# A change to a kernel

A Trainium2 kernel in raw Bass for eight cores. Each change is traced through the code before it is run; then its result is given, and at the end why.

## The inputs

From the reference program:

~~~python
kernel_name = 'mk_hybrid_d1_jaxref_1024_564f90'
~~~

The reference program's inputs, by name, type and shape, before any split over the cores:

~~~text
L0_attn_a_x: float32 [8, 4096, 1024]
L0_attn_a_Wq: float32 [2048, 1024]
L0_attn_a_Wkv_down: float32 [64, 1024]
L0_attn_a_Wk_up: float32 [2048, 64]
L0_attn_a_Wv_up: float32 [2048, 64]
L0_attn_a_Wo: float32 [1024, 2048]
L0_attn_b_q_w: float32 [1024, 1024]
L0_attn_b_q_b: float32 [1024]
L0_attn_b_k_w: float32 [1024, 1024]
L0_attn_b_k_b: float32 [1024]
L0_attn_b_v_w: float32 [1024, 1024]
L0_attn_b_v_b: float32 [1024]
L0_attn_b_out_w: float32 [1024, 1024]
L0_attn_b_out_b: float32 [1024]
L0_attn_b_proj: float32 [256, 64]
L0_attn_b_gamma: float32 [1024]
L0_attn_b_beta: float32 [1024]
L0_ffn_router_indices: int32 [2048, 2]
L0_ffn_routing_weights: float32 [2048, 8]
L0_ffn_gate_up_proj: float32 [8, 1024, 2048]
L0_ffn_gate_up_proj_bias: float32 [8, 2048]
L0_ffn_down_proj: float32 [8, 1024, 1024]
L0_ffn_down_proj_bias: float32 [8, 1024]
~~~

## The kernel

This version passes the check below. Parts that the changes do not touch are left out, as marked.

~~~python
import numpy as np
from contextlib import ExitStack
import concourse.bass as bass
import concourse.mybir as mybir
from concourse.bass_utils import run_bass_kernel_spmd
F32 = mybir.dt.float32
F16 = mybir.dt.float16
I32 = mybir.dt.int32
AX = mybir.AxisListType.X
AF = mybir.ActivationFunctionType
OP = mybir.AluOpType
NCORES = 8
T = 4096
D = 1024
NT = T // 128
# ... lines 16 to 18 left out
LN_EPS = 1e-5
# ... lines 20 to 22 left out
def build_routing(router_indices, routing_weights):
# ... lines 24 to 39 left out
    GT = len(rows) // 128
# ... lines 41 to 44 left out
    return dict(GT=GT, groups=groups, idx=np.ascontiguousarray(np.concatenate([gidx, didx], axis=1)),
                wtok=np.ascontiguousarray(wtok))
def build_program(rt):
    nc = bass.Bass("TRN2", target_bir_lowering=False)
    GT, groups = rt["GT"], rt["groups"]
# ... lines 50 to 70 left out
    dsc = lambda n, sh, dt=F32: nc.dram_tensor(n, sh, dt, kind="Internal").ap()
    xres = dsc("xres", [T, D])
# ... lines 73 to 78 left out
    with es:
        A1 = es.enter_context(nc.sbuf_tensor("A1", [128, 32768], F16))
        A2 = es.enter_context(nc.sbuf_tensor("A2", [128, 24576], F16))
        A3 = es.enter_context(nc.sbuf_tensor("A3", [128, 40960], F16))
        id_sb = es.enter_context(nc.sbuf_tensor("id_sb", [128, 128], F16))
        tri_sb = es.enter_context(nc.sbuf_tensor("tri_sb", [128, 128], F16))
        A4 = es.enter_context(nc.sbuf_tensor("A4", [128, 6656], F16))
# ... lines 86 to 91 left out
        wtk = es.enter_context(nc.sbuf_tensor("wtk", [128, 32], F32))
        st_a = es.enter_context(nc.sbuf_tensor("st_a", [128, 2 * 4 * 12], F32))
# ... lines 94 to 100 left out
        def v1(ar, c0, cols):
            return ar.ap()[:, c0:c0 + cols]
        def vf(ar, c0, cols_f32):
            return ar.ap().bitcast(F32)[:, c0 // 2:c0 // 2 + cols_f32]
# ... lines 105 to 112 left out
        xb_n = [v1(A2, 18432 + i * 1024, 1024) for i in range(4)] + \
               [v1(A3, 36864 + i * 1024, 1024) for i in range(4)]
        xt_n = [vf(A3, i * 2048, 1024) for i in range(8)]
        wq_stage = [v1(A3, 16384 + i * 1024, 1024) for i in range(16)]
        wo_stage = [v1(A3, i * 2048, 2048) for i in range(8)]
        woT = [v1(A3, 16384 + i * 1024, 1024) for i in range(8)]
        xr_n = [vf(A1, i * 2048, 1024) for i in range(4)]
        qab = [[v1(A4, 2560 + i * 2048 + j * 512, 512) for j in range(4)] for i in range(2)]
# ... lines 121 to 128 stand in the diff
        stf = [vf(A1, 24704 + j * 520, 260) for j in range(8)]
        st16b = [v1(A1, 28864 + j * 260, 260) for j in range(8)]
        st16r = [v1(A1, 30944 + i * 260, 260) for i in range(2)]
        att = [v1(A1, 31984, 512), v1(A4, 2048, 512)]
        MVB = vf(A1, 32496, 64)
        RSB = vf(A1, 32624, 32)
# ... lines 135 to 140 stand in the diff
        vwB = [v1(A2, c * 1024, 1024) for c in range(8)]
        owB = [v1(A2, 8192 + c * 1024, 1024) for c in range(8)]
        gmrf = vf(A2, 16384, 1024)
        btrf = vf(A2, 18432, 1024)
        obrf = vf(A2, 20480, 1024)
        atmB = v1(A2, 22528, 1024)
# ... lines 147 to 154 left out
        xiB = [vf(A3, 32768 + i * 2048, 1024) for i in range(2)]
        xoB = [vf(A3, 36864, 1024), vf(A3, 38912, 1024), xiB[1]]
        xnB = [v1(A4, i * 1024, 1024) for i in range(2)]
        RB = [vf(A4, 2560 + i * 2048, 1024) for i in range(2)]
        vbx = v1(A4, 4608, 1024)
        W1S = [v1(A1, 0, 16384), v1(A3, 16384, 16384)]
        W2S = [v1(A2, 8192 + i * 8192, 8192) for i in range(2)]
        b2S = [vf(A2, 4096 + i * 2048, 1024) for i in range(2)]
        xgS = [v1(A2, i * 1024, 1024) for i in range(4)] + [v1(A4, i * 1024, 1024) for i in range(2)]
# ... lines 164 to 171 stand in the diff
        sS = [vf(A1, 29824 + i * 1280, 640) for i in range(2)]
        sems = {}
        def S(name):
            if name not in sems:
                sems[name] = es.enter_context(nc.semaphore(name))
            return sems[name]
        pstage = vf(A1, 32256, 256)
# ... lines 179 to 185 stand in the diff
        NPAIR = A_HEADS // 2
        NIT = NPAIR * 8
# ... lines 188 to 190 left out
        FILL = []
        for _it in range(NIT + 1):
# ... lines 193 to 199 left out
            if 4 <= _it < NIT:
                _f += [("o", _it - 4, _h) for _h in range(2)]
            if _it == NIT:
                _f += [("o", _i, _h) for _i in range(NT - 4, NT) for _h in range(2)]
            FILL.append(_f)
        FG = [x for f in FILL for x in f]
# ... lines 206 to 214 stand in the diff
        NSLOT = 64
        NCH = NSLOT + 8
        TAIL = NSLOT - 8
        def has_x(s):
            return s % 2 == 0 and (s + 10) // 2 < NT
# ... lines 220 to 226 stand in the diff
                BF += [("at", _s)]
                BG += [("t", _s)]
            if _s + 2 < NSLOT:
                BG += [("q", _s + 2)]
            if 1 <= _s <= NSLOT:
                BG += [("a", _s - 1)]
# ... lines 233 to 238 left out
            if has_x(_s):
                BG += [("x", (_s + 10) // 2)]
            if _s + 1 < NSLOT:
                BF += [("f", 6 * (_s + 1) + _i) for _i in range(6)]
        BG_AT = {u: n for n, u in enumerate(BG)}
        BF_AT = {u: n for n, u in enumerate(BF)}
# ... lines 245 to 252 stand in the diff
            v.tensor_scalar(tt.bitcast(I32), vv.bitcast(I32), 1, None, OP.arith_shift_right).then_inc(S(sem), 1)
            v.wait_ge(S(sem), m + 1)
            v.tensor_scalar(yy.bitcast(I32), tt.bitcast(I32), -1, RSQRT_SEED, OP.mult, OP.add
                            ).then_inc(S(sem), 1)
            v.wait_ge(S(sem), m + 2)
            for r in range(3):
                v.tensor_tensor(tt, yy, yy, OP.mult).then_inc(S(sem), 1)
                v.wait_ge(S(sem), m + 3 * r + 3)
                v.scalar_tensor_tensor(tt, tt, -0.5, vv, OP.mult, OP.mult).then_inc(S(sem), 1)
                v.wait_ge(S(sem), m + 3 * r + 4)
                if r < 2:
                    v.scalar_tensor_tensor(yy, tt, 1.5, yy, OP.add, OP.mult).then_inc(S(sem), 1)
                    v.wait_ge(S(sem), m + 3 * r + 5)
        def dve_ln_rows(v, n, src, dst):
# ... lines 267 to 270 left out
            v.bn_aggr(mvR, bnR).then_inc(S("r_ag"), 1)
            v.wait_ge(S("r_ag"), n + 1)
            v.tensor_scalar(vvB, mvR[:, 1:2], LN_EPS, None, OP.add).then_inc(S("r_vv"), 1)
            v.wait_ge(S("r_vv"), n + 1)
            dve_rsqrt(v, "r_nr", 10 * n, vvB, yyB, ttB)
            v.scalar_tensor_tensor(rsR, ttB, 1.5, yyB, OP.add, OP.mult).then_inc(S("r_rs"), 1)
            v.wait_ge(S("r_rs"), n + 1)
            v.tensor_scalar(dst, src, mvR[:, 0:1], rsR, OP.subtract, OP.mult).then_inc(S("r_xn"), 1)
# ... lines 279 to 292 left out
        def gp_rows_ready(g, p):
# ... lines 294 to 297 left out
            if p == 1:
                g.wait_ge(S("b_v"), 2 * NT)
        def gp_rows_in(g, p, u0, u1):
            for u in range(u0, min(u1, GT)):
                if u >= NX:
                    g.wait_ge(S("f_tr"), p * GT + u - NX + 1)
                g.indirect_dma_start(xgS[u % NX], None, xnd, bass.IndirectOffsetOnAxis(idxT.ap()[:, u:u + 1], 0)
                                     ).then_inc(S(f"d_gx{u % NX}"), 16)
        def gp_rows_out(g, p):
            g.wait_ge(S("f_up"), (p + 1) * NJ)
            for q in range(4):
                g.wait_ge(S(f"d_ds{q}"), 16 * (p + 1) * n_of(q, 4, GT))
            for q in range(32):
                if q >= 8:
                    g.wait_ge(S("f_cb"), p * 16 + (q - 8) // 2 + 1)
                g.indirect_dma_start(dgS[q % 8], None, Dd,
                                     bass.IndirectOffsetOnAxis(idxT.ap()[:, GT + q:GT + q + 1], 0)
                                     ).then_inc(S(f"d_dg{q % 8}"), 16)
        def gp_program(g):
# ... lines 317 to 323 left out
            g.wait_ge(S("xb"), NT)
# ... lines 325 to 328 left out
            for e in range(N_EXP):
                if e >= 2:
                    g.wait_ge(S(f"d_cast{e % 2}"), 96 * (e // 2))
                for dst, src, parts in ((W1c, W1p, 4), (W2c, W2, 2)):
                    rows = D // parts
                    for q in range(parts):
                        if n > 0:
                            g.wait_ge(S("pv2"), 7 * n)
# ... lines 337 to 339 left out
            for i, w in enumerate((qw, kw, vw, ow)):
                for q in range(2):
                    g.wait_ge(S("pv2"), 7 * n)
# ... lines 343 to 348 left out
            def root(vv, c0, c1, n):
                yy, tt = yyP[:, c0:c1], ttP[:, c0:c1]
# ... lines 351 to 353 left out
                for r in range(3):
                    g.tensor_tensor(tt, yy, yy, OP.mult).then_inc(S("p_nr"), 1)
                    g.wait_ge(S("p_nr"), 12 * n + 4 * r + 2)
                    g.tensor_tensor(tt, tt, vv, OP.mult).then_inc(S("p_nr"), 1)
                    g.wait_ge(S("p_nr"), 12 * n + 4 * r + 3)
                    g.tensor_scalar(tt, tt, -0.5, 1.5, OP.mult, OP.add).then_inc(S("p_nr"), 1)
                    g.wait_ge(S("p_nr"), 12 * n + 4 * r + 4)
                    if r < 2:
                        g.tensor_tensor(yy, yy, tt, OP.mult).then_inc(S("p_nr"), 1)
                        g.wait_ge(S("p_nr"), 12 * n + 4 * r + 5)
# ... lines 364 to 370 stand in the diff
                                ).then_inc(S("b_pa"), 1)
                g.wait_ge(S("b_pa"), i + 1)
                g.tensor_tensor(r, r, obrf, OP.add).then_inc(S("b_pb"), 1)
                g.tensor_tensor(x, x, btrf, OP.add).then_inc(S("b_pr"), 1)
            g.wait_ge(S("b_obf"), 2)
            n, nv = 0, 0
            for s in range(1, NCH + 1):
# ... lines 378 to 380 left out
                if s % 2 == 1:
# ... lines 382 to 388 left out
                    for i in lanes:
                        if i == 0:
                            g.wait_ge(S("b_agi"), xin + 1)
                            g.tensor_scalar(vvP[:, 0:1], MVB[:, 2 * xin + 1:2 * xin + 2], LN_EPS, None, OP.add
                                            ).then_inc(S("p_vv"), 1)
                        else:
                            g.wait_ge(S("b_ago"), xout + 1)
                            g.tensor_scalar(vvP[:, 1:2], mvO[:, 1:2], LN2_EPS, None, OP.add).then_inc(S("p_vv"), 1)
# ... lines 397 to 400 left out
                    if xin is not None:
                        g.tensor_tensor(RSB[:, xin:xin + 1], yyP[:, 0:1], ttP[:, 0:1], OP.mult).then_inc(S("b_rs"), 1)
                    if xout is not None:
                        if xout > 0:
                            g.wait_ge(S("b_fin"), xout)
                        g.tensor_tensor(rsO, yyP[:, 1:2], ttP[:, 1:2], OP.mult).then_inc(S("b_ro"), 1)
                elif s >= 10 and (s - 10) // 2 < 16:
# ... lines 408 to 414 stand in the diff
                    root(vvP[:, 0:1], 0, 1, n)
                    n += 1
                    g.wait_ge(S("r_xn"), 16 + k)
                    g.tensor_tensor(rsR, yyP[:, 0:1], ttP[:, 0:1], OP.mult).then_inc(S("r_rs"), 1)
            gp_rows_in(g, 1, NX, GT)
            gp_rows_out(g, 1)
        def sp_w1(s, p, g, q):
            sl, e = (g + 1) % 2, groups[g][0]
            s.wait_ge(S(f"d_cast{e % 2}"), 96 * (e // 2 + 1))
            if g >= 2:
                s.wait_ge(S("f_up"), p * NJ + 8 * (g - 1))
            s.dma_start(out=W1S[sl].rearrange("p (k w) -> p k w", k=8)[:, 2 * q:2 * q + 2, :],
                        in_=W1c.rearrange("(a p) w -> a p w", p=128)[
                            groups[g][0] * 8 + 2 * q:groups[g][0] * 8 + 2 * q + 2, :, :].transpose([1, 0, 2])
                        ).then_inc(S(f"d_w1{sl}"), 16)
# ... lines 430 to 446 left out
        def sp_bw_in(s):
# ... lines 448 to 451 left out
            s.wait_ge(S("f_tr"), GT)
# ... lines 453 to 461 left out
        def sp_xc(s, p, i):
            if i >= 8:
                s.wait_ge(S(f"d_cs{i % 8}"), 16 * (p * 2 + 1))
            s.dma_start(out=xcS[i % 8], in_=xres[i * 128:(i + 1) * 128, :]).then_inc(S(f"d_xc{i % 8}"), 16)
        def sp_ffn(s, p):
            for g, (e, tile0, tiles, n, base) in enumerate(groups):
                if g + 2 < NGRP:
                    for q in range(4):
                        sp_w1(s, p, g + 2, q)
                elif g + 1 == NGRP:
# ... lines 472 to 478 stand in the diff
                    s.wait_ge(S("f_dev"), p * ND + 2 * u + 2)
                    s.dma_start(out=Dd[base + tt * 128:base + tt * 128 + m, :], in_=dsS[u % 4][0:m, :]).then_inc(S(f"d_ds{u % 4}"), 16)
                if g + 2 < NGRP:
                    sp_w2(s, p, g + 2)
# ... lines 483 to 505 stand in the diff
                             (wtk.ap()[:, :], wtok_in)):
                s.dma_start(out=dst, in_=src).then_inc(S("d_const"), 16)
            s.dma_start(out=pstage, in_=proj4).then_inc(S("d_const"), 16)
            for i in range(NT):
# ... lines 510 to 513 left out
            for i in range(NT + 3):
                if i < NT:
                    if i >= 4:
# ... lines 517 to 533 stand in the diff
                    s.wait_ge(S("fil_ev"), FG_AT[("o", k, 1)] + 1)
                    s.dma_start(out=xres[k * 128:(k + 1) * 128, :], in_=xr_n[k % 4]).then_inc(S(f"d_st{k % 4}"), 16)
                    if k < 16:
                        s.wait_ge(S("r_xn"), k + 1)
                        s.dma_start(out=xnd[k * 128:(k + 1) * 128, :], in_=xnB[k % 2]).then_inc(S(f"d_xn{k % 2}"), 16)
# ... lines 539 to 542 left out
            if NGRP > 1:
                for q in range(2):
                    sp_w1(s, 0, 1, q)
                sp_w2(s, 0, 1)
            sp_ffn(s, 0)
            def xo_in(i):
                if i >= 3:
# ... lines 550 to 560 stand in the diff
                if sl % 2 == 0:
                    i, k = (sl + 12) // 2, (sl - 10) // 2
                    if i < NT:
                        sp_xi(s, i)
# ... lines 565 to 568 left out
                elif sl >= 11:
                    k = (sl - 11) // 2
                    if k < 16:
                        s.wait_ge(S("r_xn"), 16 + k + 1)
                        s.dma_start(out=xnd[k * 128:(k + 1) * 128, :], in_=xnB[1]).then_inc(S(f"d_xn{k % 2}"), 16)
# ... lines 574 to 586 left out
                if sl == NSLOT + 3:
                    s.wait_ge(S("b_v"), 2 * NT)
                    for g in range(min(2, NGRP)):
                        sp_b2(s, 1, g)
                if sl == NCH - 1:
                    s.wait_ge(S("b_o"), 2 * NT)
# ... lines 593 to 595 left out
            for q in range(3):
                s.wait_ge(S(f"d_bst{q}"), 16 * n_of(q, 3, NT))
# ... lines 598 to 619 left out
        def b_pair(t, use):
            n = BF_AT[use]
            if n >= 2:
                kind, i = BF[n - 2]
                if kind == "at":
                    t.wait_ge(S("b_atm"), i + 1)
                else:
                    t.wait_ge(S("b_exp"), i + 1)
            return scp[n % 2].ap()
        def pe_b_x(t, i):
# ... lines 630 to 636 stand in the diff
            t.wait_ge(S("b_xev"), i + 1)
            bank = b_bank(t, ("v", n))
            xt = XTB[(i // 4) % 2]
# ... lines 640 to 740 left out
        def pe_b_tr(t, s):
            t.wait_ge(S("b_att"), 2 * s + 2)
            bank = b_bank(t, ("a", s)).bitcast(F16)
            for c in range(4):
                tr = t.transpose(bank[:, c * 128:(c + 1) * 128], att[s % 2][:, c * 128:(c + 1) * 128], id_sb.ap())
            tr.then_inc(S("b_tr"), 1)
# ... lines 747 to 756 left out
        def pe_ffn_rows_in(t, p, g):
            for u in range(groups[g][1], groups[g][1] + groups[g][2]):
                t.wait_ge(S(f"d_gx{u % NX}"), 16 * (p * n_of(u % NX, NX, GT) + u // NX + 1))
                if p * GT + u >= 2:
                    t.wait_ge(S("f_tev"), p * GT + u - 1)
                bank = pv[2 + u % 2].ap().bitcast(F16)
                for c in range(8):
                    tr = t.transpose(bank[:, c * 128:(c + 1) * 128], xgS[u % NX][:, c * 128:(c + 1) * 128],
                                     id_sb.ap())
                tr.then_inc(S("f_tr"), 1)
        def pe_ffn(t, p):
            for g, (e, tile0, tiles, n, base) in enumerate(groups):
                sl, w = (g + 1) % 2, (n + 1) // 2
                t.wait_ge(S(f"d_w1{sl}"), 64 * (p * n_of((sl + 1) % 2, 2, NGRP) + g // 2 + 1))
                t.wait_ge(S("f_tev"), p * GT + tile0 + tiles)
# ... lines 772 to 787 left out
                t.wait_ge(S(f"d_w2{g % 2}"), 16 * (p * n_of(g % 2, 2, NGRP) + g // 2 + 1))
                t.wait_ge(S("f_i"), p * NJ + 8 * (g + 1))
                if p == 1 and g == 0:
                    t.wait_ge(S("b_res"), 2 * NT)
# ... lines 792 to 802 left out
        def pe_b(t):
            t.wait_ge(S("d_bv"), 32)
            for i in range(4):
# ... lines 806 to 812 stand in the diff
                    pe_b_qk(t, s, w)
            t.wait_ge(S("d_bow"), 16)
            t.wait_ge(S("b_vbx"), 1)
            for half in range(2):
                bank = b_bank(t, ("b", half))
                for kc in range(8):
                    mm = t.matmul(bank, vbx[:, kc * 128:(kc + 1) * 128], owB[kc][:, half * 512:(half + 1) * 512],
                                  start=(kc == 0), stop=(kc == 7))
# ... lines 821 to 828 stand in the diff
                    pe_b_ato(t, s)
                if proj:
# ... lines 831 to 861 left out
        def pe_program(t):
# ... lines 863 to 866 left out
            for c in range(8):
                tr = t.transpose(bank[:, c * 64:(c + 1) * 64], kvst[0:64, c * 128:(c + 1) * 128],
                                 id_sb.ap()[0:64, 0:64])
            tr.then_inc(S("ptn"), 1)
            u += 1
            def rows_in(g, u):
                for q in range(4):
                    t.wait_ge(S("xb"), g * 4 + q + 1)
                    bank = ptn_fill(t, u)
                    for c in range(8):
                        tr = t.transpose(bank[:, c * 128:(c + 1) * 128],
                                         xb_n[(g * 4 + q) % 8][:, c * 128:(c + 1) * 128], id_sb.ap())
                    tr.then_inc(S("ptn"), 1)
# ... lines 880 to 888 left out
            def latent_rows(g, u):
                t.wait_ge(S("pre_a"), g + 1 + (8 if g > 3 else 0) + NPAIR * min(max(g - 4, 0), 2))
                bank = ptn_fill(t, u)
                for q in range(4):
                    kt = g * 4 + q
                    tr = t.transpose(bank[:, q * 64:(q + 1) * 64], latT2[0:64, kt * 128:(kt + 1) * 128],
                                     id_sb.ap()[0:64, 0:64])
                tr.then_inc(S("ptn"), 1)
# ... lines 897 to 929 left out
            def scores(x):
                it, kt = x // NT, x % NT
# ... lines 932 to 942 left out
            def piece(group, i):
                kind, a, b = group
                n = FG_AT[group]
                bank = pv[2 + n % 2].ap()
                if i == 0 and n >= 2:
                    t.wait_ge(S("fil_ev"), n - 1)
                if kind == "q":
                    mm = t.matmul(bank, GTh[i][:, b * 128:(b + 1) * 128], XT[a][i], start=(i == 0), stop=(i == 7))
                elif kind == "w":
                    t.wait_ge(S("d_wo"), 128)
                    for rr in range(8):
                        mm = t.transpose(bank.bitcast(F16)[:, rr * 128:(rr + 1) * 128],
                                         wo_stage[rr][:, a * 128:(a + 1) * 128], id_sb.ap())
                elif kind == "m":
                    hh, m = i // 2, i % 2
                    c = (a * 2 + hh) * 2 + m
                    if i == 0:
                        t.wait_ge(S("fil_ev"), FG_AT[("w", 4 * a + 3, 0)] + 1)
                    mm = t.matmul(bank[hh * 64:(hh + 1) * 64, :], vust[:, c * 64:(c + 1) * 64],
                                  woT[c % 8][:, b * 512:(b + 1) * 512], start=(m == 0), stop=(m == 1))
                else:
                    qb = a // 4
                    if i == 0:
                        t.wait_ge(S("ao"), 2 * NPAIR * (qb + 1))
                        t.wait_ge(S("fil_ev"), FG_AT[("m", NPAIR - 1, 1)] + 1)
                    mm = t.matmul(bank, aoT[qb % 2][i][:, (a % 4) * 128:(a % 4 + 1) * 128],
                                  MP[i][:, b * 512:(b + 1) * 512], start=(i == 0), stop=(i == NPAIR - 1))
                if i == PIECES[kind] - 1:
                    mm.then_inc(S("fil"), 1)
            scores(0)
            scores(1)
            for it in range(NIT):
                todo = [(x, i) for x in FILL[it] for i in range(PIECES[x[0]])]
                at = fill_at(it)
                for kt in range(NT):
# ... lines 978 to 983 stand in the diff
                        t.wait_ge(S("raw0"), it)
                    t.matmul(pv[0].ap(), latN[:, kt * 192 + 64:kt * 192 + 192], ex[:, 0:512],
                             start=(kt == 0), stop=(kt == NT - 1))
                    if kt == 0 and it >= 1:
                        t.wait_ge(S("raw1"), it)
                    mm = t.matmul(pv[1].ap(), latN[:, kt * 192:kt * 192 + 128], ex[:, 512:1024],
# ... lines 990 to 996 stand in the diff
            t.wait_ge(S("f_tev"), groups[0][2])
            for group in FILL[NIT]:
                for i in range(PIECES[group[0]]):
                    piece(group, i)
# ... lines 1001 to 1005 left out
        def act_ffn(a, p):
            def rows_in(g):
                if g >= 2:
                    a.wait_ge(S("f_up"), p * NJ + 8 * (g - 1))
                for tt in range(groups[g][2]):
                    u = groups[g][1] + tt
                    a.wait_ge(S("f_tr"), p * GT + u + 1)
# ... lines 1013 to 1027 left out
        def act_b_x(a, i):
            b = i // 4
            a.wait_ge(S("b_xt"), i + 1)
            if b >= 2:
                a.wait_ge(S("b_qk"), 16 * (b - 1))
                a.wait_ge(S("b_v"), 8 * (b - 1))
            a.copy(XTB[b % 2].rearrange("p (k w) -> p k w", k=8)[:, :, (i % 4) * 128:(i % 4 + 1) * 128],
                   pv[BG_AT[("x", i)] % 2].ap().bitcast(F16).rearrange("p (k w) -> p k w", k=8)
                   ).then_inc(S("b_xev"), 1)
# ... lines 1037 to 1082 left out
        def act_b_tr(a, s):
            b, j = s // 8, s % 8
            a.wait_ge(S("b_tr"), s + 1)
            if b >= 2:
                a.wait_ge(S("b_o"), 8 * (b - 1))
# ... lines 1088 to 1105 stand in the diff
                    act_b_ato(a, s)
                if 1 <= s <= NSLOT:
                    act_b_state(a, s - 1, 1)
# ... lines 1109 to 1114 stand in the diff
                    act_b_state(a, s, 0)
                if proj:
                    act_b_sq(a, s + 2, 0)
                if feat:
                    act_b_exp(a, s + 1, 2)
                if proj:
# ... lines 1121 to 1126 stand in the diff
                    act_b_exp(a, s + 1, 4)
                if has_x(s):
                    act_b_x(a, (s + 10) // 2)
                if feat:
                    act_b_exp(a, s + 1, 5)
        def act_program(a):
# ... lines 1133 to 1177 left out
            for x in range(NIT * NT):
                a.wait_ge(S("score"), x + 1)
                if x >= 6:
                    a.wait_ge(S("pv2"), (x - 6) // 2 + 1)
# ... lines 1182 to 1185 left out
        def dve_ffn(v, p):
            v.wait_ge(S("d_b1"), 16 * (p + 1))
            for g, (e, tile0, tiles, n, base) in enumerate(groups):
# ... lines 1189 to 1191 left out
                for j in range(9):
                    q = p * NJ + 8 * g + j
                    if j < 8:
# ... lines 1195 to 1198 left out
                        v.tensor_scalar(gS[q % 2][:, 0:2 * w].rearrange("p (x w) -> p x w", x=2),
                                        scp[0].ap().rearrange("p (x w) -> p x w", x=2)[:, :, 0:w],
                                        b1c[:, bg:bg + 1], 7.0, OP.add, OP.min).then_inc(S("f_g"), 1)
                        v.wait_ge(S("f_up"), q + 1)
                        v.tensor_scalar(uS[q % 2][:, 0:2 * w].rearrange("p (x w) -> p x w", x=2),
                                        scp[1].ap().rearrange("p (x w) -> p x w", x=2)[:, :, 0:w],
                                        b1c[:, bu:bu + 1], 7.0, OP.add, OP.min).then_inc(S("f_u"), 1)
                    if j > 0:
                        v.wait_ge(S("f_s"), q)
                        z = sS[(q - 1) % 2][:, 0:2 * w]
                        v.tensor_tensor(z, gS[(q - 1) % 2][:, 0:2 * w], z, OP.mult).then_inc(S("f_t"), 1)
                    if j < 8:
                        y = uS[q % 2][:, 0:2 * w]
                        v.wait_ge(S("f_u"), q + 1)
                        v.tensor_scalar(y, y, -7.0, 1.0, OP.max, OP.add).then_inc(S("f_c"), 1)
                    if j > 0:
                        v.wait_ge(S("f_t"), q)
                        v.wait_ge(S("f_c"), q)
                        v.tensor_tensor(ITT[g % 2][:, (j - 1) * 640:(j - 1) * 640 + 2 * w], uS[(q - 1) % 2][:, 0:2 * w],
                                        z, OP.mult).then_inc(S("f_i"), 1)
                    if p == 1 and g == 0:
                        dve_b_slot(v, NSLOT + 1 + j)
                v.wait_ge(S(f"d_b2{g % 2}"), 16 * (p * n_of(g % 2, 2, NGRP) + g // 2 + 1))
                for tt in range(tiles):
                    u, m = tile0 + tt, min(128, n - tt * 128)
                    if u >= 4:
                        v.wait_ge(S(f"d_ds{u % 4}"), 16 * (p * n_of(u % 4, 4, GT) + u // 4))
                    for half in range(2):
# ... lines 1227 to 1242 stand in the diff
            op.then_inc(S(sem), 1)
# ... lines 1244 to 1270 stand in the diff
            v.scalar_tensor_tensor(r, r, mvO[:, 0:1], gmrf, OP.subtract, OP.mult).then_inc(S("b_gm"), 1)
        def dve_b_final(v, i):
# ... lines 1273 to 1276 left out
            v.scalar_tensor_tensor(x, r, rsO, x, OP.mult, OP.add).then_inc(S("b_fin"), 1)
# ... lines 1278 to 1280 left out
        def dve_b_rows_out(v, i):
            v.wait_ge(S("r_rs"), 16 + i + 1)
            v.wait_ge(S(f"d_xn{(i + 1) % 2}"), 16 * (8 + (i + 1) // 2))
            v.tensor_scalar(xnB[1], xoB[i % 3], mvR[:, 0:1], rsR, OP.subtract, OP.mult).then_inc(S("r_xn"), 1)
        def dve_b_lin(v, s, w):
# ... lines 1286 to 1288 left out
            v.tensor_scalar(linB[s % 2][w], pv[BG_AT[("qk"[w], s)] % 2].ap(), 0.125,
                            (qb8, kb8)[w].ap()[:, s % 8:s % 8 + 1], OP.mult, OP.add).then_inc(S("b_lin"), 1)
        def dve_b_mask(v, s):
# ... lines 1292 to 1294 left out
            v.tensor_tensor(atmB.rearrange("p (x w) -> p x w", x=8),
                            scp[BF_AT[("at", s)] % 2].ap().rearrange("p (x w) -> p x w", x=8),
                            tri_sb.ap().unsqueeze(1).to_broadcast([128, 8, 128]), OP.mult).then_inc(S("b_atm"), 1)
        def dve_b_sum(v, s, p):
# ... lines 1299 to 1306 left out
            v.tensor_tensor(stf[j], pv[3].ap()[:, 0:260], stf[j], OP.add).then_inc(S("b_st"), 1)
# ... lines 1308 to 1318 left out
        def dve_b_res(v, n):
# ... lines 1320 to 1323 left out
            v.tensor_tensor(r, pv[BG_AT[("o", n)] % 2].ap(), r, OP.add).then_inc(S("b_res"), 1)
        def dve_b_slot(v, s):
# ... lines 1326 to 1354 left out
                dve_b_rows(v, done)
            if live:
# ... lines 1357 to 1375 stand in the diff
            for half in range(2):
# ... lines 1377 to 1385 stand in the diff
            v.tensor_copy(projT2.ap()[:, :], pstage).then_inc(S("pre"), 1)
            v.memset(neghalf.ap()[:, :], -0.5).then_inc(S("pre"), 1)
# ... lines 1388 to 1431 left out
            def pv_out(it):
                v.wait_ge(S("pv2"), (it + 1) * (NT // 2))
                if it > 0:
                    v.wait_ge(S("ao"), 2 * it)
                v.tensor_copy(raw[0], pv[0].ap()).then_inc(S("raw0"), 1)
                v.tensor_copy(raw[1], pv[1].ap()).then_inc(S("raw1"), 1)
            def divide(it):
                j, qb = it % NPAIR, it // NPAIR
                v.wait_ge(S("raw0"), it + 1)
                v.reciprocal(rec[0:64, :], raw[0][64:128, :]).then_inc(S("a_rcp"), 1)
                v.wait_ge(S("raw1"), it + 1)
                v.reciprocal(rec[64:128, :], raw[1][0:64, :]).then_inc(S("a_rcp"), 1)
                v.wait_ge(S("a_rcp"), 2 * (it + 1))
                for hh in range(2):
                    r0 = hh * 64
                    v.tensor_tensor(aoT[qb % 2][j][r0:r0 + 64, :], raw[hh][r0:r0 + 64, :],
                                    rec[r0:r0 + 64, :], OP.mult).then_inc(S("ao"), 1)
# ... lines 1449 to 1536 left out
~~~

## The check

Each version is built for the chip and then run in the instruction-level simulator with its race detector on. The run must end, and the outputs must be finite and agree with the reference within bounds. A version can fail by a data race, a semaphore race, a deadlock, NaN or inf, wrong values, a read of memory that it has not written, or a refusal by the build. The simulator fills memory that was never written with NaN and refuses most reads of bytes that still belong to an earlier tile. The race detector takes semaphore waits and drains, with what follows from them, as order. Queue order serves between TensorE's matmuls and transposes, except in the row-tile case below; on another engine it does not order a compute instruction's write after an earlier compute instruction's read, whatever the distance. It also counts as data races, when nothing orders them, two engines on one PSUM bank and 32-partition quadrant, reads included; two matmuls from different row tiles of one tiling mode into one bank and quadrant; and two Pool instructions in which different Q7 cores both read or both write the same 16 partitions, the cores being counted from each operand's start partition. A wait on an engine's compute instruction covers its earlier compute instructions. Most reads of SBUF or PSUM bytes last written under another tensor's name are refused, padding included.

## Change 1, to the kernel above

~~~diff
--- before.py
+++ after.py
@@ -121,8 +121,8 @@
         aoT = [[v1(A2, 17408 + i * 2048 + j * 512, 512) for j in range(4)] for i in range(2)]
         latT2 = v1(A3, 32768, 4096)
         expS = [v1(A3, 36864 + i * 1024, 1024) for i in range(4)] + [v1(A2, 21504 + i * 1024, 1024) for i in range(2)]
-        rec = vf(A3, 24576, 512)
-        raw = [vf(A3, 25600 + i * 1024, 512) for i in range(2)]
+        rec = vf(A2, 23552, 512)
+        raw = [vf(A2, 8192, 512), vf(A2, 15360, 512)]
         XTB = [v1(A1, i * 4096, 4096) for i in range(2)]
         vB = [v1(A1, 8192 + i * 4160, 4160) for i in range(2)]
         aTB = [v1(A1, 16512 + i * 4096, 4096) for i in range(2)]
@@ -135,6 +135,8 @@
         bnI, bnO, bnR = [st_a.ap()[:, i:i + 12] for i in (0, 12, 24)]
         mvO, mvR = [st_a.ap()[:, i:i + 2] for i in (36, 38)]
         vvB, yyB, ttB = [st_a.ap()[:, i:i + 1] for i in (40, 41, 42)]
+        vvF, yyF, ttF = [st_a.ap()[:, i:i + 4] for i in (52, 56, 60)]
+        bnF = [bnI, bnO, bnR, st_a.ap()[:, 64:76], st_a.ap()[:, 76:88]]
         vvP, yyP, ttP = [st_a.ap()[:, i:i + 2] for i in (44, 46, 48)]
         rsO, rsR = [st_a.ap()[:, i:i + 1] for i in (50, 51)]
         rcB = [vf(A1, 32752 + 8 * i, 4) for i in range(2)]
@@ -164,8 +166,8 @@
         NX = len(xgS)
         XgT = [v1(A3, i * 5120, 5120) for i in range(2)]
         ITT = [v1(A3, 10240, 5120), v1(A3, 32768, 5120)]
-        dgS = [v1(A3, i * 1024, 1024) for i in range(8)]
-        dsS = [v1(A1, 16384 + i * 1024, 1024) for i in range(4)]
+        dgS = [v1(A3, 32768 + i * 1024, 1024) for i in range(8)]
+        dsS = [v1(A1, 16448 + i * 1024, 1024) for i in range(4)]
         b1c = vf(A4, 2048, 128)
         gS = [vf(A1, 24704 + i * 1280, 640) for i in range(2)]
         uS = [vf(A1, 27264 + i * 1280, 640) for i in range(2)]
@@ -179,7 +181,7 @@
         NGRP = len(groups)
         NJ = NGRP * 8
         ND = 2 * GT
-        xcS = [vf(A1, i * 2048, 1024) for i in range(8)]
+        xcS = [vf(A1, c, 1024) for c in (4096, 6144, 12352, 14400, 20608, 22656)] + [vf(A4, 2560, 1024), vf(A1, 16512, 1024)]
         def n_of(slot, mod, total):
             return len(range(slot, total, mod))
         NG = NT // 4
@@ -206,9 +208,13 @@
         FG_AT = {x: n for n, x in enumerate(FG)}
         NFG = len(FG)
         PIECES = {"q": 8, "w": 1, "m": 4, "o": 4}
+        def q_first(it):
+            return it < NIT and FILL[it][0:1] != [] and FILL[it][0][0] == "q"
         def fill_at(it):
             n = sum(PIECES[x[0]] for x in FILL[it])
             spread = [kt for kt in range(6, 30) if kt % 3]
+            if q_first(it):
+                return [0, 0, 0] + (spread[19 - n:] if n <= 16 else list(range(NT - n + 3, NT)))
             if n <= 16:
                 return spread[16 - n:]
             return list(range(4, 8)) + list(range(NT - n + 4, NT)) if n > 20 else [4, 6, 8, 10] + list(range(12, n + 8))
@@ -220,7 +226,7 @@
         BG = []
         for _i in range(4):
             BG += [("x", _i), ("v", 2 * _i), ("v", 2 * _i + 1)]
-        BG += [("x", 4), ("q", 0), ("k", 0), ("q", 1), ("k", 1), ("b", 0), ("b", 1)]
+        BG += [("q", 0), ("k", 0), ("q", 1), ("k", 1), ("b", 0), ("b", 1), ("x", 4)]
         BF = [("f", _i) for _i in range(6)]
         for _s in range(NCH):
             if _s < NSLOT:
@@ -245,8 +251,10 @@
         def norms_of(s):
             i, k = (s + 11) // 2, (s - 9) // 2
             return (i if i < NT else None, k if 0 <= k < NT else None)
-        def xi_at(i):
-            return (i % 2, i // 2 + 1) if i < 6 else (0, i - 2)
+        def xn_of(i):
+            return xnB[i % 2] if i < 6 else xnB[0]
+        def rs_of(i):
+            return 1 if i < 4 else 2 if i < 6 else i - 3
         def kv_before(s):
             return 2 * s if s <= TAIL else 2 * TAIL + (s - TAIL)
         def dve_rsqrt(v, sem, m, vv, yy, tt):
@@ -364,7 +372,7 @@
             def prep(i):
                 x, r = xoB[i % 3], RB[i % 2]
                 g.wait_ge(S(f"d_bo{i % 3}"), 16 * (i // 3 + 1))
-                g.wait_ge(S("b_rs"), i + 1)
+                g.wait_ge(S("b_rs"), rs_of(i))
                 if i >= 2:
                     g.wait_ge(S("b_fin"), i - 1)
                 g.tensor_scalar(r, x, MVB[:, 2 * i:2 * i + 1], RSB[:, i:i + 1], OP.subtract, OP.mult
@@ -408,7 +416,7 @@
                     k = (s - 10) // 2
                     g.wait_ge(S("r_ag"), 16 + k + 1)
                     if n > 0 and norms_of(s - 1)[0] is not None:
-                        g.wait_ge(S("b_rs"), norms_of(s - 1)[0] + 1)
+                        g.wait_ge(S("b_rs"), rs_of(norms_of(s - 1)[0]))
                     g.tensor_scalar(vvP[:, 0:1], mvR[:, 1:2], LN_EPS, None, OP.add).then_inc(S("p_vv"), 1)
                     nv += 1
                     g.wait_ge(S("p_vv"), nv)
@@ -472,7 +480,7 @@
                     if p == 0:
                         sp_bw_in(s)
                     s.wait_ge(S("f_up"), (p + 1) * NJ)
-                    for i in range(8):
+                    for i in range(7):
                         sp_xc(s, p, i)
                 for tt in range(tiles):
                     u, m = tile0 + tt, min(128, n - tt * 128)
@@ -483,23 +491,22 @@
                     sp_b2(s, p, g + 2)
             if p == 0:
                 sp_b_consts(s)
+            for q in range(4):
+                s.wait_ge(S(f"d_ds{q}"), 16 * (p + 1) * n_of(q, 4, GT))
+            sp_xc(s, p, 7)
             dst = xres if p == 0 else out
             for i in range(16):
                 s.wait_ge(S("f_cb"), p * 16 + i + 1)
                 s.dma_start(out=dst[i * 128:(i + 1) * 128, :], in_=xcS[i % 8]).then_inc(S(f"d_cs{i % 8}"), 16)
                 if 8 <= i + 6 < 16:
+                    if p == 0 and i - 2 < 6:
+                        s.wait_ge(S("b_xn"), i - 1)
                     sp_xc(s, p, i + 6)
-                if p == 0 and i in (11, 12):
-                    s.wait_ge(S(f"d_cs{i - 11}"), 16)
-                    sp_xi(s, i - 11)
             for q in range(8):
                 s.wait_ge(S(f"d_cs{q}"), 32 * (p + 1))
         def sp_xi(s, i):
-            if i >= 6:
-                s.wait_ge(S("b_xn"), i)
-            elif i >= 2:
-                s.wait_ge(S("b_xn"), i - 1)
-            s.dma_start(out=xiB[xi_at(i)[0]], in_=xres[i * 128:(i + 1) * 128, :]).then_inc(S(f"d_bx{xi_at(i)[0]}"), 16)
+            s.wait_ge(S("b_xn"), i)
+            s.dma_start(out=xiB[0], in_=xres[i * 128:(i + 1) * 128, :]).then_inc(S("d_bx"), 16)
         def sp_program(s):
             for dst, src in ((id_sb.ap()[:, :], identity), (tri_sb.ap()[:, :], trimask),
                              (qb8.ap()[:, :], qbcol), (kb8.ap()[:, :], kbcol), (idxT.ap()[:, :], idx_in),
@@ -517,17 +524,14 @@
                         s.wait_ge(S(f"d_st{i % 4}"), 16 * (i // 4))
                     s.dma_start(out=xr_n[i % 4], in_=x_in[i * 128:(i + 1) * 128, :]).then_inc(S(f"d_x3{i % 4}"), 16)
                 if i == 24:
-                    for q in range(2):
+                    for q in range(4):
                         sp_w1(s, 0, 0, q)
                     if NGRP > 1:
                         for q in range(2, 4):
                             sp_w1(s, 0, 1, q)
                 if i == 31:
-                    s.wait_ge(S("pv2"), NIT * (NT // 2))
+                    s.wait_ge(S("ao"), 2 * NIT)
                     sp_w2(s, 0, 0)
-                    s.wait_ge(S("ao"), 2 * NIT)
-                    for q in range(2, 4):
-                        sp_w1(s, 0, 0, q)
                     s.dma_start(out=b1c, in_=b1cols).then_inc(S("d_b1"), 16)
                 if i >= 3:
                     k = i - 3
@@ -550,11 +554,8 @@
                     s.wait_ge(S(f"d_bst{i % 3}"), 16 * (i // 3))
                     if i - 3 < 16:
                         s.wait_ge(S("r_xn"), 16 + i - 2)
-                elif i == 2:
-                    s.wait_ge(S("b_xn"), 6)
                 s.dma_start(out=xoB[i % 3], in_=xres[i * 128:(i + 1) * 128, :]).then_inc(S(f"d_bo{i % 3}"), 16)
-            for i in range(2, 7):
-                sp_xi(s, i)
+            sp_xi(s, 6)
             for i in range(3):
                 xo_in(i)
             for sl in range(2, NCH + 1):
@@ -630,7 +631,7 @@
             t.wait_ge(S("b_xn"), i + 1)
             bank = b_bank(t, ("x", i)).bitcast(F16)
             for c in range(8):
-                tr = t.transpose(bank[:, c * 128:(c + 1) * 128], xnB[0][:, c * 128:(c + 1) * 128], id_sb.ap())
+                tr = t.transpose(bank[:, c * 128:(c + 1) * 128], xn_of(i)[:, c * 128:(c + 1) * 128], id_sb.ap())
             tr.then_inc(S("b_xt"), 1)
         def pe_b_v(t, n):
             i, half = n // 2, n % 2
@@ -806,7 +807,6 @@
                 pe_b_x(t, i)
                 pe_b_v(t, 2 * i)
                 pe_b_v(t, 2 * i + 1)
-            pe_b_x(t, 4)
             t.wait_ge(S("d_bqk"), 32)
             for s in range(2):
                 for w in range(2):
@@ -821,8 +821,11 @@
                 mm.then_inc(S("b_ob"), 1)
             for f in range(6):
                 pe_b_feat(t, 0, f)
-            t.wait_ge(S("b_one"), 2)
+            pe_b_x(t, 4)
+            t.wait_ge(S("b_one"), 1)
             for s in range(NSLOT + 1):
+                if s == 8:
+                    t.wait_ge(S("b_one"), 2)
                 live, proj, feat = s < NSLOT, s + 2 < NSLOT, s + 1 < NSLOT
                 if live:
                     pe_b_at(t, s)
@@ -978,6 +981,9 @@
                     x = it * NT + kt
                     if x + 2 < NIT * NT:
                         scores(x + 2)
+                    if kt == 0 and q_first(it):
+                        for i in range(3):
+                            piece(*todo[i])
                     t.wait_ge(S("exp"), x + 1)
                     ex = expS[x % 6]
                     if kt == 0 and it >= 1:
@@ -990,7 +996,7 @@
                                   start=(kt == 0), stop=(kt == NT - 1))
                     if kt % 2 == 1:
                         mm.then_inc(S("pv2"), 1)
-                    if kt in at:
+                    if kt in at and (kt > 0 or not q_first(it)):
                         piece(*todo[at.index(kt)])
             t.wait_ge(S("fil_ev"), FG_AT[("o", NT - 4, 0)])
             pe_ffn_rows_in(t, 0, 0)
@@ -1088,18 +1094,18 @@
             a.copy(aTB[b % 2][:, j * 512:(j + 1) * 512], pv[BG_AT[("a", s)] % 2].ap().bitcast(F16)[:, 0:512]
                    ).then_inc(S("b_aev"), 1)
         def act_b(a):
-            for q in range(8):
-                a.wait_ge(S(f"d_cs{q}"), 32)
             for i in range(4):
                 act_b_x(a, i)
                 act_b_v(a, 2 * i)
                 act_b_v(a, 2 * i + 1)
-            act_b_x(a, 4)
             for s in range(2):
                 for w in range(2):
                     act_b_sq(a, s, w)
             for f in range(6):
                 act_b_exp(a, 0, f)
+            for q in range(2):
+                a.wait_ge(S(f"d_cs{q}"), 32)
+            act_b_x(a, 4)
             for s in range(NCH):
                 live, proj, feat = s < NSLOT, s + 2 < NSLOT, s + 1 < NSLOT
                 if live:
@@ -1109,6 +1115,9 @@
                 if feat:
                     act_b_exp(a, s + 1, 0)
                     act_b_exp(a, s + 1, 1)
+                if s == 1:
+                    for q in range(4, 8):
+                        a.wait_ge(S(f"d_cs{q}"), 32)
                 if 1 <= s <= NSLOT:
                     act_b_tr(a, s - 1)
                 if live:
@@ -1121,6 +1130,9 @@
                     act_b_sq(a, s + 2, 1)
                 if feat:
                     act_b_exp(a, s + 1, 3)
+                if s == 0:
+                    for q in range(2, 4):
+                        a.wait_ge(S(f"d_cs{q}"), 32)
                 if s + 8 < 2 * NT:
                     act_b_v(a, s + 8)
                 if feat:
@@ -1227,16 +1239,19 @@
                         v.wait_ge(S("f_dn"), p * ND + 2 * u + half + 1)
                         v.tensor_tensor(dsS[u % 4][0:m, half * 512:(half + 1) * 512], pv[half].ap()[0:m, :],
                                         b2S[g % 2][0:m, half * 512:(half + 1) * 512], OP.add).then_inc(S("f_dev"), 1)
-            for i in range(16):
-                x = xcS[i % 8]
-                v.wait_ge(S(f"d_xc{i % 8}"), 16 * (p * 2 + i // 8 + 1))
-                for j in range(2):
-                    q = 2 * i + j
-                    v.wait_ge(S(f"d_dg{q % 8}"), 16 * (p * 4 + q // 8 + 1))
-                    v.scalar_tensor_tensor(x, dgS[q % 8], wtk.ap()[:, q:q + 1], x, OP.mult, OP.add
-                                           ).then_inc(S(("f_ca", "f_cb")[j]), 1)
-                    if j == 0:
-                        v.wait_ge(S("f_ca"), p * 16 + i + 1)
+            if p == 1:
+                for i in range(16):
+                    dve_combine(v, p, i)
+        def dve_combine(v, p, i):
+            x = xcS[i % 8]
+            v.wait_ge(S(f"d_xc{i % 8}"), 16 * (p * 2 + i // 8 + 1))
+            for j in range(2):
+                q = 2 * i + j
+                v.wait_ge(S(f"d_dg{q % 8}"), 16 * (p * 4 + q // 8 + 1))
+                v.scalar_tensor_tensor(x, dgS[q % 8], wtk.ap()[:, q:q + 1], x, OP.mult, OP.add
+                                       ).then_inc(S(("f_ca", "f_cb")[j]), 1)
+                if j == 0:
+                    v.wait_ge(S("f_ca"), p * 16 + i + 1)
         def dve_b_stats(v, src, bn, mv, sem, ag, n):
             for half in range(2):
                 op = v.bn_stats(bn[:, half * 6:half * 6 + 6], src[:, half * 512:(half + 1) * 512])
@@ -1244,27 +1259,32 @@
             v.wait_ge(S(sem), n)
             v.bn_aggr(mv, bn).then_inc(S(ag), 1)
         def dve_b_in(v, i):
-            v.wait_ge(S(f"d_bx{xi_at(i)[0]}"), 16 * xi_at(i)[1])
-            dve_b_stats(v, xiB[xi_at(i)[0]], bnI, MVB[:, 2 * i:2 * i + 2], "b_bni", "b_agi", i + 1)
+            v.wait_ge(S("d_bx"), 16 * (i - 5))
+            dve_b_stats(v, xiB[0], bnI, MVB[:, 2 * i:2 * i + 2], "b_bni", "b_agi", i + 1)
         def dve_b_out(v, i):
             v.wait_ge(S("b_res"), 2 * i + 2)
             if i > 0:
                 v.wait_ge(S("b_ro"), i)
             dve_b_stats(v, RB[i % 2], bnO, mvO, "b_bno", "b_ago", i + 1)
         def dve_b_apply(v, i):
-            v.wait_ge(S("b_rs"), i + 1)
-            if i >= 1:
+            v.wait_ge(S("b_rs"), rs_of(i))
+            if i >= 6:
                 v.wait_ge(S("b_xt"), i)
-            v.tensor_scalar(xnB[0], xiB[xi_at(i)[0]], MVB[:, 2 * i:2 * i + 1], RSB[:, i:i + 1],
+            elif i >= 2:
+                v.wait_ge(S("b_xt"), i - 1)
+            v.tensor_scalar(xn_of(i), xiB[0] if i >= 6 else xcS[i], MVB[:, 2 * i:2 * i + 1], RSB[:, i:i + 1],
                             OP.subtract, OP.mult).then_inc(S("b_xn"), 1)
         def dve_b_first(v, i):
-            dve_b_in(v, i)
-            v.wait_ge(S("b_agi"), i + 1)
-            v.tensor_scalar(vvB, MVB[:, 2 * i + 1:2 * i + 2], LN_EPS, None, OP.add).then_inc(S("b_vv"), 1)
-            v.wait_ge(S("b_vv"), i + 1)
-            dve_rsqrt(v, "b_nr", 10 * i, vvB, yyB, ttB)
-            v.scalar_tensor_tensor(RSB[:, i:i + 1], ttB, 1.5, yyB, OP.add, OP.mult).then_inc(S("b_rs"), 1)
-            dve_b_apply(v, i)
+            v.wait_ge(S("f_cb"), i + 1)
+            dve_b_stats(v, xcS[i], bnF[i % 5], MVB[:, 2 * i:2 * i + 2], "b_bni", "b_agi", i + 1)
+        def dve_b_roots(v, n, i0, i1):
+            vv, yy, tt = [x[:, 0:i1 - i0] for x in (vvF, yyF, ttF)]
+            v.wait_ge(S("b_agi"), i1)
+            v.tensor_scalar(vv, MVB[:, 2 * i0:2 * i1].rearrange("p (i w) -> p i w", w=2)[:, :, 1], LN_EPS, None, OP.add
+                            ).then_inc(S("b_vv"), 1)
+            v.wait_ge(S("b_vv"), n + 1)
+            dve_rsqrt(v, "b_nr", 10 * n, vv, yy, tt)
+            v.scalar_tensor_tensor(RSB[:, i0:i1], tt, 1.5, yy, OP.add, OP.mult).then_inc(S("b_rs"), 1)
         def dve_b_gamma(v, i):
             r = RB[i % 2]
             v.wait_ge(S("b_ago"), i + 1)
@@ -1357,19 +1377,29 @@
                 dve_b_sum(v, s, 1)
                 dve_b_attn(v, s, 1)
         def dve_b(v):
-            dve_b_first(v, 0)
-            for q in range(8):
-                v.wait_ge(S(f"d_cs{q}"), 32)
             v.wait_ge(S("d_bc"), 64)
             for j in range(8):
                 op = v.memset(stf[j], 0.0)
             op.then_inc(S("b_z"), 1)
-            for i in range(2):
-                v.memset(vB[i].rearrange("p (x w) -> p x w", w=65)[:, :, 64:65], 1.0).then_inc(S("b_one"), 1)
+            v.memset(vB[0].rearrange("p (x w) -> p x w", w=65)[:, :, 64:65], 1.0).then_inc(S("b_one"), 1)
             v.tensor_copy(vbx.rearrange("p (k w) -> p k w", k=8),
                           vbc.ap().unsqueeze(2).to_broadcast([128, 8, 128])).then_inc(S("b_vbx"), 1)
-            for i in range(1, 5):
+            for i in range(4):
+                dve_combine(v, 0, i)
                 dve_b_first(v, i)
+            dve_b_roots(v, 0, 0, 4)
+            dve_b_apply(v, 0)
+            for i in range(4, 6):
+                dve_combine(v, 0, i)
+                dve_b_first(v, i)
+                dve_b_apply(v, i - 3)
+            dve_b_roots(v, 1, 4, 6)
+            dve_b_apply(v, 3)
+            dve_combine(v, 0, 6)
+            for i in range(4, 6):
+                dve_b_apply(v, i)
+            for i in range(7, 9):
+                dve_combine(v, 0, i)
             for s in range(2):
                 for w in range(2):
                     dve_b_lin(v, s, w)
@@ -1377,9 +1407,14 @@
                 v.wait_ge(S("b_ob"), half + 1)
                 o = obrf[:, half * 512:(half + 1) * 512]
                 v.tensor_tensor(o, pv[BG_AT[("b", half)] % 2].ap(), o, OP.add).then_inc(S("b_obf"), 1)
-            dve_b_first(v, 5)
+            for i in range(9, 16):
+                dve_combine(v, 0, i)
             v.wait_ge(S("b_z"), 1)
             for s in range(NSLOT + 1):
+                if s == 1:
+                    for q in range(2, 4):
+                        v.wait_ge(S(f"d_cs{q}"), 32)
+                    v.memset(vB[1].rearrange("p (x w) -> p x w", w=65)[:, :, 64:65], 1.0).then_inc(S("b_one"), 1)
                 dve_b_slot(v, s)
         def dve_program(v):
             v.wait_ge(S("d_const"), 112)
~~~

### Trace

1. Hunks in order.
 - `rec`/`raw` move from A3 to A2.
 - New `vvF, yyF, ttF, bnF` in st_a.
 - `dgS` goes to A3 32768+, `dsS` to A1 16448+.
 - `xcS` is scattered over A1 and A4.
 - `q_first`/`fill_at` place three pieces at kt 0.
 - BG puts x4 after b1.
 - `xi_at` is replaced by `xn_of`/`rs_of`.
 - Pool waits on `b_rs` are recounted.
 - SP xc/xi loads and waits change; w1 quarters 2, 3 load at i 24; `sp_w2` waits on `ao`.
 - PE: x4 is later, `b_one` is split, fills come early.
 - ACT: `d_cs` waits are split.
 - DVE: pass-0 combines are interleaved with the first norms, with batched roots.

2. A2 placement, in f16 columns. `rec` is 23552..24576, exactly the end of A2 and after expS (21504..23552). `raw` is 8192..9216 and 15360..16384. W2S[0] covers 8192..16384, and `sp_w2(s, 0, 0)` now follows `s.wait_ge(S("ao"), 2 * NIT)`, which comes after the last reads of raw and rec. Lines 105 to 112, with the other attention buffers, are left out, so overlap with those cannot be tested. The early w1 quarters write A3 24576..32768, which rec and raw have vacated. Among printed names only wq_stage also lies there, and it belongs to the start.

3. xcS against its neighbours. Slots: 4096..6144, 6144..8192, 12352..14400, 14400..16448, 20608..22656, 22656..24704, A4 2560..4608, and 16512..18560. dsS is 16448..20544, so slots 0 to 6 miss it by exact edges. Slot 7 overlaps it, and its load follows waits on every `d_ds{q}`. W1S[0] (0..16384) is read by the up matmuls; the loads follow `s.wait_ge(S("f_up"), (p + 1) * NJ)`. gS starts at 24704, clear.

4. dgS at 32768..40960 covers ITT[1], xiB and xoB. Gathers wait for all of `d_ds`, whose stores follow `f_dev`, which follows `f_dn`; ITT[1] has been read by then. In phase B, `sp_xi(s, 6)` and `xo_in(0)` are issued after `d_cs` reaches 32 in all slots, hence after `f_cb` 16. In pass 1 the final-store waits (`d_bst`) are printed ahead of the omitted tail that should hold the second `sp_ffn`; its exact place is unseen.

5. Does SP reload a slot while the norm still reads it? At i=2, SP waits `f_cb` 3 and `b_xn` 1, then loads tile 8 into slot 0. At i=4: `b_xn` 3, slot 2. At i=7: `b_xn` 6, slot 5. At i=9, tile 15 goes to slot 7, which no norm reads. Each `b_xn` also covers the earlier bn_stats. Each reload also waits `d_cs` 16.

6. Can that cycle? DVE runs combines 0..3 from preloaded tiles, roots, then apply 0, so SP passes i=2. Combine 4, apply 1; combine 5, apply 2 (`b_xt` 1); apply 3 (`b_xt` 2); combine 6; applies 4 and 5 (`b_xt` 3, 4). PE x3 needs `b_xn` 4 from DVE. Combine 8 needs tile 8, loaded at i=2, and gathers q=16, 17, which wait `f_cb` 5. All are earlier events.

7. ACT now waits `d_cs0` and `d_cs1` at 32 before x4, so it needs combine 9, which comes after lin and `b_obf`. Those need PE q/k and b0/b1. PE issues b0 (BG index 16) after the readers of q1 (14), and x4 is index 18, after b1. ACT has done sq and exp before its wait, so nothing DVE needs lies behind it. PE issues x4 after the slot-0 features, matching BG order. No cycle.

8. ACT writes over xcS. x0..x3 fill XTB[0] at 0..4096 and v0..v7 fill vB[0] at 8192..12352, both clear of xcS. x4 writes 4096..8192 after `d_cs` 0, 1. v8 writes vB[1] at 12352..16512 after `d_cs` 2, 3 inside s==0; its last 64 columns belong to dsS[0], whose store SP awaited before any combine store. aTB[0] is first written at s=1, after `d_cs` 4..7. aTB[1] comes at s=9.

9. Ones columns. PE waits `b_one` 1, then 2 at s=8, where block 1 begins. DVE sets vB[1] at s==1 after `d_cs` 2, 3. ACT's v writes take the other 64 columns of each 65, which are different bytes.

10. Statistics. st_a has 96 fp32 columns; the new views end at 88. bnF[0] is rewritten by tile 5, after `b_agi` 4 was awaited in roots 0. Tile 6 rewrites bnI after `b_agi` 6. The Trainium skill's vector page warns that the DRAIN after every DVE op does not make a same-engine read after write safe; roots waits on `b_agi`, `b_vv` and each `b_nr` step, and apply waits on `b_rs`. One rsqrt gives 2+3+3+2 = 10 increments, matching `10 * n`. The second root rewrites yyF/ttF after `b_rs` 1 was awaited. Widths are 4 and 2 on both sides.

11. `b_rs` now reads 1 for tiles 0..3, 2 for tiles 4 and 5, then 3 for tile 6 from Pool: `i - 3` agrees. Pool's increment for 6 follows `b_agi` 7, which DVE reaches after `b_rs` 2. Lines 382 to 388 and 397 to 400 could hold another `b_rs` wait; they are left out.

12. xnB. Tiles 1, 3, 5 use xnB[1] and PE reads `xn_of(i)`. Apply i in 2..5 waits `b_xt` i-1, so tile i-2 has been read. Apply 6 waits `b_xt` 6. That also covers PE's read of xnB[1] before `dve_b_rows_out` writes it. `d_bx`: tile 6 waits 16, tile 7 waits 32, one load at a time through `b_xn`.

13. Fill lists. spread has 16 entries; n=8 gives 3+5 and n=16 gives 3+13. For n=20, `range(15, 32)` gives 17, plus 3. The kt==0 guard prevents a repeat. The first piece waits `fil_ev` n-1, an evacuation of PE work from earlier iterations, so it cannot depend on later PE work. If FILL[0] began with a q, its n<2 would skip the wait; lines 193 to 199, which decide this, are left out.

14. vB[0] memset and stf memset no longer follow `d_cs`. W1S[0], gS and uS readers are behind `f_up`, `f_i` and the `f_dn` waits DVE made, and xcS does not touch either region.

15. Weighing. No printed line yields a race, cycle or wrong count. The riskiest new access is SP's reload of xcS slots 0..5 while DVE normalises from them, closed by `s.wait_ge(S("b_xn"), i - 1)`. Residual risk lies in the omitted A2/A3 layout and hidden `b_rs` waits. The forecast is a pass.

Verdict before the run: it passes the check (chance of passing: 77 in 100).

### Result

The version passed the check. It also gave the right result on a Trainium2 chip.

## Why change 1 passed

A near version failed with a data race:

~~~text
RaceCondition: Single-core race (core 0)
WRITE(A1) without proper synchronization with prior op WRITE(A1) that updates d_xc3 to 16, but this WRITE only waited on d_xc3 >= 0. The prior op is SDMA packets on HWDGE queue of SP (qSPDynamicHW) engines 0,1,2,3,4,5,6,7,8,9,10,11,12,13,14,15 (#207 on engine 0).
Prior Instruction I-2830 :  SP DMACopy out=[dt.float32@A1_set+7200:[[16384, 128], [1, 1024]]] in=[dt.float32@xres_set+393216:[[1024, 128], [1, 1024]]] queue=qSPDynamicHW mode=Copy oob_is_err=True cce_op=AluOpType.bypass single_packet=False ant_dge_precooked=True  update:S[d_xc3]+=16
[cut]
~~~

From that version to this one:

~~~diff
--- before.py
+++ after.py
@@ -168,5 +168,5 @@
         ITT = [v1(A3, 10240, 5120), v1(A3, 32768, 5120)]
         dgS = [v1(A3, 32768 + i * 1024, 1024) for i in range(8)]
-        dsS = [v1(A1, 16384 + i * 1024, 1024) for i in range(4)]
+        dsS = [v1(A1, 16448 + i * 1024, 1024) for i in range(4)]
         b1c = vf(A4, 2048, 128)
         gS = [vf(A1, 24704 + i * 1280, 640) for i in range(2)]
~~~

A tight fit is in A1. `xcS` slot 3 is `vf(A1, 14400, 1024)`, f16 columns 14400..16448. SP loads it early: `for i in range(7):` with `sp_xc(s, p, i)` comes right after the wait for `f_up`, and before any wait for the last group's `f_dev`. DVE may then still be writing `dsS` from the down results.

`dsS = [v1(A1, 16448 + i * 1024, 1024) for i in range(4)]` starts exactly where slot 3 ends. It ends at 20544, 64 columns before slot 4 at 20608. Slot 7 (16512..18560) does overlap `dsS`, so its load is held back until every `d_ds{q}` wait has passed.

The near version started `dsS` at 16384, so `dsS[0]` shared columns 16384..16448 with slot 3. The message's prior write is the SP copy to float32 offset 7200, which is f16 column 14400. Its source offset 393216 is row 384, tile 3, and it raises `d_xc3`. The later write waited only on `d_xc3 >= 0`. The message does not name it, but the one line that differs moves only `dsS`, and the only printed write to `dsS` is the DVE `tensor_tensor`; of its four buffers only `dsS[0]` reached slot 3. Nothing orders that write with the early load, and the check counts such a pair as a data race. The 64-column shift removes the shared bytes.

Reloads of slots 0 to 5 are held behind the norms by `s.wait_ge(S("b_xn"), i - 1)`.

The trace in hindsight. The forecast was right. Step 3 decided it: it placed `dsS` at 16448..20544 against every slot and saw that slot 7 alone waits for `d_ds`. It is false in one detail, "slots 0 to 6 miss it by exact edges": they do miss it, but only slot 3 meets `dsS` at an edge (16448), while slot 4 starts at 20608, 64 columns past its end.

The closing step ranked the slot reloads as riskiest; the near run shows the 16448 edge was at least as fragile.

Steps 2, 4, 11 and 13 rested partly on left-out lines: other A2 buffers, the pass-1 tail, hidden `b_rs` waits and the first fill lists. The pass settles those doubts for this run.

To carry over. When buffers are repacked and some loads are issued before neighbouring writers finish, compute each early-loaded slot's start and end in one unit against every buffer still live, and check that each overlapping slot has its own wait.
